# A change to a kernel

A Trainium2 kernel in raw Bass. Each change is traced through the code before it is run; then its result is given, and at the end why.

## The inputs

From the reference program:

~~~python
kernel_name = 'mk_adj_resnorm_d1_adj_r2_4d28b4'
_drawn_inputs = setup_inputs
def setup_inputs(seed: int=0):
    np.random.seed(seed)
    _w = jnp.asarray
    def _rec_inputs():
        import jax
        import jax.numpy as jnp
        _gk = jax.random.key(seed)
        x = -0.0002928 + 1 * jax.random.normal(jax.random.fold_in(_gk, 1), (8, 1024, 256), jnp.float32)
        _a = jax.random.bernoulli(jax.random.fold_in(_gk, 2), 0.0078125, (8, 1024, 1024))
        adj = _a
        return (x, adj)
    x, adj = _rec_inputs()
    def _L0_gnn_setup():
        import jax, jax.numpy as jnp
        import numpy as np
        QUERY_DIM = 256
        HEADS = 4
        DIM_HEAD = 64
        INNER = HEADS * DIM_HEAD
        B, N = (4, 1024)
        key = jax.random.key(seed)
        ks = jax.random.split(key, 6)
        s = 1.0 / np.sqrt(QUERY_DIM)
        x = jax.random.normal(ks[0], (B, N, QUERY_DIM), dtype=jnp.float32)
        adjacency_mask = jax.random.randint(ks[1], (B, N, N), 0, 2) > 0
        Wq = jax.random.normal(ks[2], (QUERY_DIM, INNER), dtype=jnp.float32) * s
        Wk = jax.random.normal(ks[3], (QUERY_DIM, INNER), dtype=jnp.float32) * s
        Wv = jax.random.normal(ks[4], (QUERY_DIM, INNER), dtype=jnp.float32) * s
        Wo = jax.random.normal(ks[5], (INNER, QUERY_DIM), dtype=jnp.float32) * (1.0 / np.sqrt(INNER))
        bo = jnp.zeros((QUERY_DIM,), dtype=jnp.float32)
        return {'x': x, 'adjacency_mask': adjacency_mask, 'Wq': Wq, 'Wk': Wk, 'Wv': Wv, 'Wo': Wo, 'bo': bo}
    _L0_gnn_all = _L0_gnn_setup()
    _L0_gnn_in = {k: v for k, v in _L0_gnn_all.items() if k in ('Wq', 'Wk', 'Wv', 'Wo', 'bo')}
    del _L0_gnn_all
    return {'x': x, 'adj': adj, 'L0_gnn_Wq': _L0_gnn_in['Wq'], 'L0_gnn_Wk': _L0_gnn_in['Wk'], 'L0_gnn_Wv': _L0_gnn_in['Wv'], 'L0_gnn_Wo': _L0_gnn_in['Wo'], 'L0_gnn_bo': _L0_gnn_in['bo']}
def setup_inputs(seed=0):
    import zlib
    import numpy as np
    out = dict(_drawn_inputs(seed))
    spreads = {'L0_gnn_bo': (0.0, 0.1)}
    factors = {}
    for name, (base, spread) in spreads.items():
        noise = np.random.default_rng([zlib.crc32(name.encode()), seed]).standard_normal(out[name].shape)
        drawn = base * np.exp(spread * noise) if base else spread * noise
        out[name] = jnp.asarray(drawn.astype(out[name].dtype))
    for name, factor in factors.items():
        out[name] = (out[name] * factor).astype(out[name].dtype)
    return out
~~~

## The kernel

This version passes the check below. Parts that the changes do not touch are left out, as marked.

~~~python
from contextlib import ExitStack
import concourse.bass as bass
from concourse import mybir
F32 = mybir.dt.float32
F32R = mybir.dt.float32r
BF16 = mybir.dt.bfloat16
U8 = mybir.dt.uint8
ALU = mybir.AluOpType
ACT = mybir.ActivationFunctionType
AX_X = mybir.AxisListType.X
P = 128
HALF = 512
COLUMNS = (slice(0, 64), slice(64, 128))
BIG = 2.0 ** 80
BATCHES = 8
EPS = 1e-5
def phase_order(pp, first=False, last=False):
    end = last and pp == 1
    extra = {
        0: {1: [("prj", 1), ("prj", 2)], 2: [("split", 0)], 3: [("v", 2), ("v", 3)], 5: [("o", 0), ("prj", 3)], 6: [("conv", 0)],
            7: [("o", 1), ("prj_early", 0), ("split", 1)]},
        1: {0: [("conv", 1)], 1: [("prj", 1), ("prj", 2)], 2: [("dev", 0)], 3: [("o", 2), ("o", 3)], 4: [("conv", 2)],
            5: [("prj", 3), ("prj_early", 0), ("dev", 1), ("scale", 0)], 6: [("scale", 2), ("conv", 3)],
            7: [("v", 0), ("v", 1), ("scale", 4), ("scale", 6)]},
    }[pp]
    after = {0: {6: [("st", 0)]}, 1: {0: [("st", 1)], 1: [("agg", 0)], 4: [("st", 2), ("st", 3)], 5: [("agg", 1)]}}[pp]
    if first:
        extra = {0: [("conv", 3)], 1: [("prj", 0), ("prj", 1), ("prj", 2), ("split_w", 0)], 3: [("v", 3)], 5: [("prj", 3), ("split", 0)],
                 6: [("conv", 0)], 7: [("prj_early", 0), ("split", 1)]}
        after = {}
    if end:
        extra = {1: [("o", 2), ("o", 3)], 2: [("dev", 0)], 3: [("dev", 1)], 4: [("scale", 0), ("scale", 2)], 5: [("scale", 4), ("scale", 6)]}
        after = {0: [("st", 1)], 1: [("agg", 0)], 2: [("st", 2), ("st", 3), ("agg", 1)]}
    blocks = []
    for n in range(8):
        order = [("mt", 0), ("max", (-1, 0)), ("max", (-1, 1))] if first and n == 0 else []
        if n == 0:
            attention = [("att_before", 6), ("att_before", 7)]
        elif end and n > 4:
            attention = [("att", n - 1)]
        else:
            attention = [("att", n - 2), ("att", n - 1)] if n % 2 == 0 else []
        if end and n == 7:
            order += [("s", (n, 0)), ("s", (n, 1)), ("norm_own", 0)] + attention
        else:
            order += [("max", (n, 0)), ("s", (n, 0)), ("s", (n, 1)), ("max", (n, 1))]
            if n % 4 == 1:
                order.append(("norm", n // 4))
            order += attention
        if n % 4 == 0:
            order.append(("raw", 0 if n else 1))
        order += after.get(n, [])
        if n % 4 == row_sums_at(end):
            order.append(("l", 0 if n > 4 else 1))
        items = extra.get(n, [])
        if n % 4 == 3 and not (end and n == 7):
            place = len([kind for kind, _ in items if kind == "o"])
            items = items[:place] + [("mt", n // 4 + 1)] + items[place:]
        order += items
        blocks.append(order)
    return blocks
def row_sums_at(end):
    return 1 if end else 2
ORDERS = [phase_order(0), phase_order(1)]
FIRST_ORDER = phase_order(0, first=True)
LAST_ORDERS = [phase_order(0, last=True), phase_order(1, last=True)]
def blocks_of(b, pp):
    if b == pp == 0:
        return FIRST_ORDER
    return (LAST_ORDERS if b == BATCHES - 1 else ORDERS)[pp]
def steps_of(b, pp):
    return [step for block in blocks_of(b, pp) for step in block]
PROLOGUE = [("prj", 0), ("prj", 1), ("max", (3, 0)), ("keep", 0), ("keep", 1), ("conv", 1), ("max", (4, 0)), ("prj", 2), ("keep", 2), ("max", (5, 0)),
            ("max", (6, 0)), ("prj", 3), ("keep", 3), ("max", (3, 1)), ("max", (4, 1)), ("conv", 2), ("v", 0), ("max", (5, 1)),
            ("v", 1), ("max", (6, 1)), ("v", 2)]
FIRST_MAXIMA = [(n - 3, a) for kind, (n, a) in [step for step in PROLOGUE if step[0] == "max"]]
UNITS = ((0, 0), (1, 0), (1, 1), (0, 1))
BANKS_OF = {"s": 2, "max": 2, "prj": 1, "prj_early": 1, "mt": 1, "v": 1, "o": 1, "l": 1, "norm": 1, "norm_own": 1}
class BankRing:
    def __init__(self, banks):
        self.banks, self.n, self.held = banks, 0, [None] * len(banks)
    def skip(self, kind):
        self.n += BANKS_OF.get(kind, 0)
    def take(self, kind, idx, b, pp):
        got = []
        for part in range(BANKS_OF[kind]):
            k = self.n % len(self.banks)
            got.append((self.banks[k], self.held[k]))
            self.held[k] = (kind, (*idx, part) if BANKS_OF[kind] == 2 else idx, b, pp)
            self.n += 1
        return got
def masked_attention_residual_norm(nc, xt, x, adj, adjt, wq, wk, wv, wo, bo, out):
    B, N, D = x.shape
    H = 4
    DH = D // H
    PAIRS = H // 2
    T = N // P
    KT = D // P
    SCALE = DH ** -0.5
    RING = 4
    WARM = 9
    assert B == BATCHES and T == 8 and KT == 2 and DH == 64 and PAIRS == 2 and N == 2 * HALF
    xt_v = xt.rearrange("b (k p) n -> b p k n", p=P)
    x_v = x.rearrange("b (t p) d -> b p t d", p=P)
    out_v = out.rearrange("b (t p) d -> b p t d", p=P)
    adj_v = adj.rearrange("b (c t p) n -> b c p t n", p=P, t=2)
    adjt_v = adjt.rearrange("b (c t p) n -> b c p t n", p=P, t=2)
    w_v = [w.rearrange("(k p) n -> p k n", p=P) for w in (wq, wk, wv, wo)]
    with ExitStack() as ctx:
        def sb(name, shape, dt=F32):
            return ctx.enter_context(nc.sbuf_tensor(name, shape, dt))
        def psum(name, shape):
            return ctx.enter_context(nc.psum_tensor(name, shape, F32))
        def sem(name):
            return ctx.enter_context(nc.semaphore(name))
        w_sb = [sb(f"w{n}", [P, KT, D]) for n in ("q", "k", "v", "o")]
        bias_row = sb("bias_row", [P, D])
        ident = sb("ident", [P, P])
        ones = sb("ones", [P, DH])
        eps = sb("eps", [P, 1])
        two = sb("two", [P, 1])
        sel = sb("sel", [P, P], F32R)
        sel_col = sb("sel_col", [P, 1])
        sel_t = sb("sel_t", [P, T // 2])
        place = sb("place", [P, T // 2])
        place_t = sb("place_t", [P, T // 2, 2])
        mrow = sb("mrow", [P, 2, HALF], F32R)
        xt_sb = sb("xt_sb", [P, KT, N])
        x_parts = [sb(f"x_{part}", [P, KT, N], F32R) for part in ("hi", "lo")]
        w_parts = [[sb(f"w{n}_{part}", [P, KT, D], F32R) for part in ("hi", "lo")] for n in ("q", "k", "v")]
        adj_u8 = [sb(f"adj_u8_{i}", [P, 2, N], U8) for i in range(3)]
        mask_n = sb("mask_n", [P, T, N], BF16)
        mask_t = sb("mask_t", [P, T, N], U8)
        staged = [sb(f"staged{i}", [P, 4, N], F32R) for i in range(2)]
        hi = [[t[:, 0], t[:, 2]] for t in staged]
        lo = [[t[:, 1], t[:, 3]] for t in staged]
        plain = sb("plain", [P, 2, N])
        v_sb = sb("v_sb", [P, T, D])
        probs = [sb(f"probs{i}", [P, 2, 2, HALF]) for i in range(RING)]
        psums = sb("psums", [P, 2, 2, HALF])
        raw = sb("raw", [P, 2, HALF])
        ot = sb("ot", [P, PAIRS, N])
        sums = sb("sums", [P, N])
        rsum = sb("rsum", [P, N])
        y = sb("y", [P, T, D])
        mx = sb("mx", [P, T, 2, 2])
        m = sb("m", [P, P])
        stats = sb("stats", [P, T, 6])
        mv = sb("mv", [P, T, 2])
        near = sb("near", [P, T])
        var = sb("var", [P, T])
        newton_t = sb("newton_t", [P, T])
        rstd = sb("rstd", [P, T])
        shift = sb("shift", [P, T])
        all_banks = [psum(f"ps{i}", [P, HALF]) for i in range(7)]
        ot_ps = psum("ot_ps", [P, HALF])
        names = ("wq_in wk_in wv_in wo_in bias_in xt_first wq2_in wk2_in xt0_in xt1_in adj_in0 adj_in1 adj_in2 mask0_in mask1_in mask2_in mask3_in x0_in x1_in out0_st out1_st w_pool "
                 "ident_set const_set sel_set st_full pv_done ot_out max_full mt_full prj_full prj_out v_full l_full o_full "
                 "masked max_red m_done mrow_done lo_done n_done half_done l_copied r_near newton weighed y_sum y_stat y_aggr "
                 "pair_done xh_done xl_done wh_done wl_done y_rstd y_tail tail_done y_done p_ready hi_done v_ready conv near_done sum_done xb_done")
        S = {n: sem(n) for n in names.split()}
        w_in = [S["wq_in"], S["wk_in"], S["wv_in"], S["wo_in"]]
        xt_in = [S["xt0_in"], S["xt1_in"]]
        adj_in = [S[f"adj_in{i}"] for i in range(3)]
        mask_in = [S[f"mask{c}_in"] for c in range(4)]
        x_in, out_st = [S["x0_in"], S["x1_in"]], [S["out0_st"], S["out1_st"]]
        def n_unit(s, n, a, h):
            return s * 32 + (4 * n + 2 * a + h + 1)
        def n_tile(s, n):
            return s * T + (n + 1)
        def n_max(s, i, a, h):
            if s == 0 and i < T // 2:
                return 2 * FIRST_MAXIMA.index((i, a)) + h + 1
            return s * 32 + (4 * i + 2 * a + h + 1)
        def n_half(s, f):
            return s * 2 + (f + 1)
        def n_sum(s, n):
            return s * 14 + (n // 4) * 7 + (n % 4) * 2 + 1
        def n_prj(s, k):
            return s * 4 + (k + 1)
        def n_four(b, c):
            return b * 4 + (c + 1)
        def max_of(s, n):
            return s + (n + 5) // T, (n + 5) % T
        def block_before(s, n):
            return (s, n - RING) if n >= RING else (s - 1, n - RING + T)
        def bank_free(kind, idx, b, pp):
            s = b * 2 + pp
            if kind == "s":
                return S["p_ready"], n_unit(s, *idx)
            if kind == "max":
                n, a, h = idx
                return S["max_red"], n_max(*max_of(s, n), a, h)
            if kind == "mt":
                return S["mrow_done"], n_half(s, idx)
            if kind == "prj":
                return S["prj_out"], n_prj(s + 1, idx)
            if kind == "prj_early":
                return S["prj_out"], n_prj(s + 2, idx)
            if kind == "v":
                return S["v_ready"], n_four(b + 1 if pp else b, idx)
            if kind == "l":
                return S["l_copied"], n_half(s - idx, idx)
            if kind == "norm":
                return S["n_done"], n_half(s - 1, idx)
            if kind == "norm_own":
                return S["n_done"], n_half(s, idx)
            return S["y_sum"], n_four(b - 1, idx)
        def present(kind, idx, pp, first, last):
            if kind == "prj":
                return not last or pp == 0
            if kind == "prj_early":
                return not last
            if kind == "mt":
                return not (last and pp == 1 and idx == 2)
            if kind == "max":
                return not (last and pp == 1 and idx[0] >= 3)
            if kind == "v":
                return not (last and pp == 1)
            if kind in ("att_before", "norm") or kind in ("l", "raw") and idx == 1:
                return not (first and pp == 0)
            if kind == "split":
                return not last
            if kind in ("o", "st", "agg", "dev", "scale"):
                return not first
            return True
        def drive(body):
            for b in range(B):
                body(b, b % 2, b == 0, b == B - 1)
        block = ctx.enter_context(nc.Block())
        @block.sync
        def _(sp):
            def load_adj(b, c):
                n = n_four(b, c) - 1
                if n >= 3:
                    sp.wait_ge(S["conv"], n - 2)
                sp.dma_start(adj_u8[n % 3][:], adj_v[b, c]).then_inc(adj_in[n % 3], 16)
            def load_mask(b, c):
                if b > 0:
                    sp.wait_ge(S["masked"], n_unit(b * 2 - 1, 4 + c, 1, 1))
                sp.dma_start(mask_t[:, 2 * c:2 * c + 2], adjt_v[b, c]).then_inc(mask_in[c], 16)
            def load_xt(b, f):
                if b == 1:
                    sp.wait_ge(S["prj_full"], n_prj(1, 2 * f + 1))
                    sp.wait_ge(S["v_full"], n_four(0, 2 * f + 1))
                elif b > 1:
                    sp.wait_ge(S["xl_done"], n_half(b - 2, f))
                fs = slice(f * HALF, (f + 1) * HALF)
                sp.dma_start(xt_sb[:, :, fs], xt_v[b][:, :, fs]).then_inc(xt_in[f], 16)
            def store(b, f):
                sp.wait_ge(S["y_done"], b * T + (T // 2) * (f + 1))
                h = slice(f * T // 2, (f + 1) * T // 2)
                sp.dma_start(out_v[b][:, h], y[:, h]).then_inc(out_st[f], 16)
            def load_x(b, f):
                if b > 0:
                    store(b - 1, f)
                    sp.wait_ge(out_st[f], b * 16)
                h = slice(f * T // 2, (f + 1) * T // 2)
                sp.dma_start(y[:, h], x_v[b][:, h]).then_inc(x_in[f], 16)
            def body(b, par, first, last):
                if first:
                    load_xt(1, 1)
                if not last:
                    for c in range(1 if first else 0, 3):
                        load_adj(b + 1, c)
                if b + 2 < B:
# ... lines 267 to 298 left out
            for c in range(4):
                if c < 2:
                    sp.wait_ge(S["y_done"], (B - 1) * T + 2 * c + 2)
                else:
                    sp.wait_ge(S["tail_done"], 2 * c - 2)
                h = slice(2 * c, 2 * c + 2)
# ... lines 305 to 308 left out
        def _(pe):
            ring = BankRing(all_banks)
            def take(kind, idx, b, pp):
                banks = []
                for bank, before in ring.take(kind, idx, b, pp):
                    if before is not None:
                        pe.wait_ge(*bank_free(*before))
                    banks.append(bank)
                return banks
# ... lines 318 to 332 left out
            def attend_tile(s, n, a):
                pp, j, f = s % 2, 2 * (n % 4) + a, n // 4
                if j == 0 and s + f > 0:
                    pe.wait_ge(S["ot_out"], n_half(s, f) - 1)
                if a == 0 and pp == 0 and f == 0:
                    pe.wait_ge(S["v_ready"], n_four(s // 2, n))
                pe.wait_ge(S["p_ready"], n_unit(s, n, a, 1))
                for h in range(2):
                    c = (pp * 2 + h) * DH
                    last = nc.tensor.matmul(ot_ps[h * DH:(h + 1) * DH], v_sb[:, j, c:c + DH], probs[n % RING][:, h, a],
                                            start=(j == 0), stop=(j == T - 1))
                return last
            def attend(s, n):
                attend_tile(s, n, 0)
                attend_tile(s, n, 1).then_inc(S["pv_done"], 1)
            def maxima(s, i, a, banks):
                r = s % 2
                if i == 0:
                    pe.wait_ge(S["hi_done"], n_prj(s, 1 + a))
                if i == T // 2:
                    pe.wait_ge(S["hi_done"], n_prj(s, 3))
                for h in range(2):
                    own = slice(h * DH, (h + 1) * DH)
                    nc.tensor.matmul(banks[h][:], hi[r][0][own, i * P:(i + 1) * P], hi[r][1][own, a * HALF:(a + 1) * HALF],
                                     start=True, stop=True).then_inc(S["max_full"], 1)
            def rows(s, f, bank):
                pe.wait_ge(S["m_done"], n_half(s, f) * 2)
                nc.tensor.matmul(bank[:, 0:P], m[:], ident[:], start=True, stop=True).then_inc(S["mt_full"], 1)
            def first_project(pp, k, bank, late=None):
                which, f = UNITS[k]
                for kt in range(KT):
                    if kt and late is not None:
                        pe.wait_ge(late, 16)
                    for half in COLUMNS:
                        last = nc.tensor.matmul(bank[half], w_sb[which][:, kt, pp * P + half.start:pp * P + half.stop],
                                                xt_sb[:, kt, f * HALF:(f + 1) * HALF], start=(kt == 0), stop=(kt == KT - 1))
                last.then_inc(S["prj_full"], 1)
# ... lines 370 to 382 left out
            def values(c, bank):
                xh, xl = x_parts
                wh, wl = w_parts[2]
                terms = ((xh, wh), (xh, wl), (xl, wh))
                for t in range(2):
                    j = 2 * c + t
                    for n, (tokens, weights) in enumerate(terms):
                        for kt in range(KT):
                            last = nc.tensor.matmul(bank[:, t * D:(t + 1) * D], tokens[:, kt, j * P:(j + 1) * P], weights[:, kt, :],
                                                    start=(n == kt == 0), stop=(n == 2 and kt == KT - 1))
                last.then_inc(S["v_full"], 1)
            def first_values(c, bank):
                for t in range(2):
                    j = 2 * c + t
                    for kt in range(KT):
                        for half in COLUMNS:
                            last = nc.tensor.matmul(bank[half, t * D:(t + 1) * D], xt_sb[:, kt, j * P + half.start:j * P + half.stop],
                                                    w_sb[2][:, kt, :], start=(kt == 0), stop=(kt == KT - 1))
                last.then_inc(S["v_full"], 1)
            def row_sums(s, f, bank):
                pe.wait_ge(S["sum_done"], n_sum(s, 4 * f + 3))
                for h in range(2):
                    last = nc.tensor.matmul(bank[h * DH:(h + 1) * DH, :], ones[:], psums[:, h, f], start=True, stop=True)
                last.then_inc(S["l_full"], 1)
            def output(c, bank):
                for t in range(2):
                    i = 2 * c + t
                    for kt in range(KT):
                        for half in COLUMNS:
                            last = nc.tensor.matmul(bank[half, t * D:(t + 1) * D], ot[:, kt, i * P + half.start:i * P + half.stop],
                                                    w_sb[3][:, kt, :], start=(kt == 0), stop=(kt == KT - 1))
                last.then_inc(S["o_full"], 1)
            def body(b, par, first, last):
                for pp in range(2):
                    s = b * 2 + pp
                    for kind, idx in steps_of(b, pp):
# ... lines 419 to 433 left out
                        if kind == "s":
                            scores(s, *idx, banks)
                        elif kind == "max":
                            maxima(*max_of(s, idx[0]), idx[1], banks)
                        elif kind == "mt":
# ... lines 439 to 460 left out
            for kind, idx in PROLOGUE:
# ... lines 462 to 464 left out
                if kind == "prj":
                    if idx == 1:
                        pe.wait_ge(S["wk_in"], 16)
                    if idx == 2:
                        pe.wait_ge(xt_in[1], 16)
                    first_project(0, idx, banks[0], xt_in[0] if idx == 0 else None)
                elif kind == "v":
                    if idx == 0:
                        pe.wait_ge(S["wv_in"], 16)
                    first_values(idx, banks[0])
                else:
                    maxima(0, idx[0] - 3, idx[1], banks)
            pe.wait_ge(S["wo_in"], 16)
# ... lines 478 to 480 left out
            drive(body)
            end = 2 * B - 1
            sums_at = [take("l", 1, B, 0)[0][:, 0:HALF // 2] for _ in range(2)]
            def add_sums(part, start=False, stop=False):
                for c in range(2):
                    for h in range(2):
                        last = nc.tensor.matmul(sums_at[c][h * DH:(h + 1) * DH], ones[:], part[:, h, c * HALF // 2:(c + 1) * HALF // 2],
                                                start=start, stop=stop)
                    if stop:
                        last.then_inc(S["l_full"], 1)
            attend_tile(end, T - 1, 0)
            add_sums(probs[(T - 1) % RING][:, :, 0], start=True)
            pe.wait_ge(S["p_ready"], n_unit(end, T - 1, 1, 1))
            add_sums(probs[(T - 1) % RING][:, :, 1])
            bank, = take("o", 0, B, 0)
            pe.wait_ge(S["n_done"], n_half(end, 0))
            output(0, bank)
            pe.wait_ge(S["sum_done"], n_sum(end, 5))
            add_sums(psums[:, :, 1])
            pe.wait_ge(S["pair_done"], 1)
            add_sums(psums[:, :, 0], stop=True)
            attend_tile(end, T - 1, 1).then_inc(S["pv_done"], 1)
            for c in range(1, 4):
                bank, = take("o", c, B, 0)
# ... lines 505 to 508 left out
        def _(dve):
            ring = BankRing(all_banks)
            def mask(s, n, a, banks):
                j, f = 2 * (n % 4) + a, n // 4
                if s % 2 == 0 and f == 0 and a == 0:
                    dve.wait_ge(mask_in[n], 16 * (s // 2 + 1))
                for h in range(2):
                    dve.wait_ge(S["st_full"], n_unit(s, n, a, h))
                    nc.vector.scalar_tensor_tensor(out=banks[h][:], in0=mask_t[:, j, f * HALF:(f + 1) * HALF], scalar=-1.0, in1=banks[h][:],
                                                   op0=ALU.add, op1=ALU.add).then_inc(S["masked"], 1)
            def sum_pair():
                both = probs[6 % RING]
                dve.wait_ge(S["l_full"], n_half(2 * B - 1, 0))
                nc.vector.tensor_tensor(out=psums[:, :, 0], in0=both[:, :, 0], in1=both[:, :, 1], op=ALU.add).then_inc(S["pair_done"], 1)
            def maxima(s, i, a, banks):
# ... lines 524 to 526 left out
                for h in range(2):
                    dve.wait_ge(S["max_full"], n_max(s, i, a, h))
                    nc.vector.tensor_tensor_reduce(
                        out=banks[h][:], in0=banks[h][:], in1=mask_n[:, i, a * HALF:(a + 1) * HALF], scale=1.0,
                        scalar=-3.0e38, op0=ALU.add, op1=ALU.max, accum_out=mx[:, i, h, a:a + 1]).then_inc(S["max_red"], 1)
                if i % 4 == 3 and a == 1:
                    f = i // 4
# ... lines 534 to 536 left out
                    for at in (0, DH):
                        nc.vector.tensor_reduce(m[:, at:at + T], mx[:, 4 * f:4 * f + 4], AX_X, ALU.max).then_inc(S["m_done"], 1)
            def rows(s, f, bank):
                dve.wait_ge(S["mt_full"], n_half(s, f))
                rows = slice(0, DH + T)
                nc.vector.tensor_tensor(out=mrow[rows, f % 2].rearrange("p (t q) -> p t q", q=P),
                                        in0=bank[rows, 0:P].rearrange("p (a q) -> p a q", a=1).to_broadcast([DH + T, T // 2, P]),
                                        in1=place[rows].to_broadcast([DH + T, T // 2, P]),
                                        op=ALU.mult).then_inc(S["mrow_done"], 1)
            def normalise(s, f, bank):
                if s >= 2:
                    dve.wait_ge(S["o_full"], n_four(s // 2 - 1, 2 * f + 1))
                dve.wait_ge(S["weighed"], n_half(s, f))
                dve.wait_ge(S["newton"], n_half(s, f) * 2)
                nc.vector.tensor_tensor(out=ot[:, s % 2, f * HALF:(f + 1) * HALF], in0=bank[:], in1=raw[:, f], op=ALU.mult).then_inc(S["n_done"], 1)
            def residual(b, c, bank):
                dve.wait_ge(S["xb_done"], b * 2 + c // 2 + 1)
                dve.wait_ge(S["o_full"], n_four(b, c))
                ys = y[:, 2 * c:2 * c + 2, :]
                nc.vector.tensor_tensor(out=ys, in0=bank[:].rearrange("p (t d) -> p t d", t=2), in1=ys,
                                        op=ALU.add).then_inc(S["y_sum"], 1)
            def statistics(b, c):
                dve.wait_ge(S["y_sum"], n_four(b, c))
                for t in range(2 * c, 2 * c + 2):
                    nc.vector.bn_stats(stats[:, t, :], y[:, t, :]).then_inc(S["y_stat"], 1)
            def aggregate(b, tiles):
                dve.wait_ge(S["y_stat"], b * T + tiles.stop)
                for t in range(T)[tiles]:
                    nc.vector.bn_aggr(mv[:, t, :], stats[:, t, :]).then_inc(S["y_aggr"], 1)
            def finish(tiles, count):
                def link(n):
                    dve.wait_ge(S["y_tail"], count * 4 + n)
                v, r, t = var[:, tiles], near[:, tiles], newton_t[:, tiles]
                nc.vector.tensor_scalar(v, mv[:, tiles, 1], EPS, None, ALU.add).then_inc(S["y_tail"], 1)
                dve.wait_ge(S["near_done"], 4 * B + 2 * count)
                nc.vector.tensor_tensor(out=t, in0=r, in1=r, op=ALU.mult).then_inc(S["y_tail"], 1)
                link(2)
                nc.vector.scalar_tensor_tensor(out=t, in0=t, scalar=-0.5, in1=v, op0=ALU.mult, op1=ALU.mult).then_inc(S["y_tail"], 1)
                link(3)
                nc.vector.scalar_tensor_tensor(out=rstd[:, tiles], in0=t, scalar=1.5, in1=r, op0=ALU.add, op1=ALU.mult).then_inc(S["y_tail"], 1)
                link(4)
            def scale(tiles):
                for t in range(T)[tiles]:
                    nc.vector.tensor_scalar(y[:, t, :], y[:, t, :], mv[:, t, 0:1], rstd[:, t:t + 1],
                                            ALU.subtract, ALU.mult).then_inc(S["tail_done"], 1)
            def body(b, par, first, last):
                for pp in range(2):
                    s = b * 2 + pp
                    for kind, idx in steps_of(b, pp):
                        if not present(kind, idx, pp, first, last):
                            ring.skip(kind)
                            continue
                        banks = [bank for bank, _ in ring.take(kind, idx, b, pp)] if kind in BANKS_OF else []
                        if kind == "s":
                            mask(s, *idx, banks)
                        elif kind == "max":
                            maxima(*max_of(s, idx[0]), idx[1], banks)
                        elif kind == "mt":
# ... lines 595 to 612 left out
            nc.vector.tensor_reduce(sel_col[:], sel_t[:], AX_X, ALU.add).then_inc(S["sel_set"], 1)
            nc.vector.tensor_reduce(place[:], place_t[:], AX_X, ALU.add).then_inc(S["sel_set"], 1)
            dve.wait_ge(S["sel_set"], 4)
            nc.vector.tensor_copy(sel[:], sel_col[:].to_broadcast([P, P])).then_inc(S["sel_set"], 1)
            nc.vector.tensor_scalar(place[:], place[:], -1.0, None, ALU.mult).then_inc(S["sel_set"], 1)
            dve.wait_ge(S["sel_set"], 6)
            for kind, idx in PROLOGUE:
                if kind not in BANKS_OF:
                    continue
                banks = [bank for bank, _ in ring.take(kind, idx, -1, 1)]
                if kind == "max":
                    maxima(0, idx[0] - 3, idx[1], banks)
            drive(body)
# ... lines 626 to 641 left out
            for c in range(1, 4):
                if c > 1:
                    residual(B - 1, c, out_banks[c])
                statistics(B - 1, c)
                aggregate(B - 1, slice(0, 4) if c == 1 else slice(2 * c, 2 * c + 2))
            for c in range(2):
                tiles = slice(T // 2 + 2 * c, T // 2 + 2 * c + 2)
# ... lines 649 to 651 left out
        def _(act):
            ring = BankRing(all_banks)
            def convert(b, c):
                n = n_four(b, c) - 1
                act.wait_ge(adj_in[n % 3], 16 * (n // 3 + 1))
                if b > 0:
                    act.wait_ge(S["max_red"], n_max(b * 2 - 1, 2 * c + 1, 1, 1))
                nc.scalar.activation(mask_n[:, 2 * c:2 * c + 2, :], adj_u8[n % 3][:], ACT.Copy, bias=-1.0, scale=1.0).then_inc(S["conv"], 1)
            def exp(s, n, a, banks):
                if a == 0 and s * T + n >= RING:
                    before = block_before(s, n)
                    act.wait_ge(S["pv_done"], n_tile(*before))
                    act.wait_ge(S["sum_done"], n_sum(*before))
                for h in range(2):
                    act.wait_ge(S["masked"], n_unit(s, n, a, h))
                    nc.scalar.activation(probs[n % RING][:, h, a], banks[h][:], ACT.Exp, scale=SCALE * BIG).then_inc(S["p_ready"], 1)
            def split_tokens(b, f):
                fs = slice(f * HALF, (f + 1) * HALF)
                act.wait_ge(xt_in[f], 16 * b + 16)
                if b > 1:
                    act.wait_ge(S["prj_full"], n_prj(b * 2 - 1, 2 * f + 1))
                    act.wait_ge(S["v_full"], n_four(b - 1, 2 * f + 1))
                nc.scalar.copy(x_parts[0][:, :, fs], xt_sb[:, :, fs]).then_inc(S["xh_done"], 1)
            def split_weights():
                for n, late in enumerate(("wq2_in", "wk2_in", "wv_in")):
                    act.wait_ge(S[late], 16)
                    nc.scalar.copy(w_parts[n][0][:], w_sb[n][:]).then_inc(S["wh_done"], 1)
            def complement(count, queries, place):
                act.wait_ge(S["newton"], count * 2 - 1)
                nc.scalar.activation(place, sums[:, queries], ACT.Identity, bias=two[:, 0:1], scale=-1.0).then_inc(S["newton"], 1)
            def near_reciprocal(count, queries):
                nc.scalar.activation(rsum[:, queries], sums[:, queries], ACT.Ln).then_inc(S["r_near"], 1)
                act.wait_ge(S["r_near"], count * 2 - 1)
                nc.scalar.activation(rsum[:, queries], rsum[:, queries], ACT.Exp, scale=-1.0).then_inc(S["r_near"], 1)
            def high_part(s, k, bank):
                which, f = UNITS[k]
                act.wait_ge(S["prj_full"], n_prj(s, k))
                nc.scalar.activation(hi[s % 2][which][:, f * HALF:(f + 1) * HALF], bank[:], ACT.Copy,
                                     scale=1.0 if which else 1.0 / BIG).then_inc(S["hi_done"], 1)
            def rounded_part(s, k):
                which, f = UNITS[k]
                fs = slice(f * HALF, (f + 1) * HALF)
                act.wait_ge(S["prj_out"], n_prj(s, k))
                nc.scalar.copy(hi[s % 2][which][:, fs], plain[:, which, fs]).then_inc(S["hi_done"], 1)
            def whole_part(s, k, bank):
                which, f = UNITS[k]
                act.wait_ge(S["prj_full"], n_prj(s, k))
                if s > 0:
                    act.wait_ge(S["lo_done"], n_prj(s - 1, k))
                nc.scalar.activation(plain[:, which, f * HALF:(f + 1) * HALF], bank[:], ACT.Copy,
                                     scale=1.0 if which else 1.0 / BIG).then_inc(S["prj_out"], 1)
            def values(b, c, bank):
                act.wait_ge(S["v_full"], n_four(b, c))
                if b > 0:
                    act.wait_ge(S["pv_done"], n_tile(b * 2 - 1, 4 + c))
                nc.scalar.copy(v_sb[:, 2 * c:2 * c + 2, :], bank[:].rearrange("p (t d) -> p t d", t=2)).then_inc(S["v_ready"], 1)
            def attention(s, f):
                act.wait_ge(S["pv_done"], n_tile(s, 4 * f + 3))
                if s > 0:
                    act.wait_ge(S["n_done"], n_half(s - 1, f))
                nc.scalar.copy(raw[:, f], ot_ps[:]).then_inc(S["ot_out"], 1)
            def row_sums(s, f, bank):
                fs = slice(f * HALF, (f + 1) * HALF)
                act.wait_ge(S["l_full"], n_half(s, f))
                if s > 0:
                    act.wait_ge(S["n_done"], n_half(s - 1, f))
                nc.scalar.copy(sums[:, fs], bank[:]).then_inc(S["l_copied"], 1)
                act.wait_ge(S["l_copied"], n_half(s, f))
                near_reciprocal(n_half(s, f), fs)
            def deviation(b, tiles, count):
                act.wait_ge(S["y_aggr"], b * T + tiles.stop)
                nc.scalar.activation(near[:, tiles], mv[:, tiles, 1], ACT.Ln, bias=eps[:, 0:1], scale=1.0).then_inc(S["near_done"], 1)
                act.wait_ge(S["near_done"], count * 2 - 1)
                nc.scalar.activation(near[:, tiles], near[:, tiles], ACT.Exp, scale=-0.5).then_inc(S["near_done"], 1)
            def scale(b, tiles):
                if tiles.start % 4 == 0:
                    act.wait_ge(S["y_rstd"], n_half(b, tiles.start // 4) * 7)
                for t in range(T)[tiles]:
                    nc.scalar.activation(y[:, t, :], y[:, t, :], ACT.Identity, bias=shift[:, t:t + 1],
                                         scale=rstd[:, t:t + 1]).then_inc(S["y_done"], 1)
            def body(b, par, first, last):
                for pp in range(2):
                    s = b * 2 + pp
                    for kind, idx in steps_of(b, pp):
# ... lines 736 to 741 left out
                        if not present(kind, idx, pp, first, last):
                            ring.skip(kind)
                            continue
                        taken = ring.take(kind, idx, b, pp) if kind in BANKS_OF else []
                        banks = [bank for bank, _ in taken]
                        if kind == "split_w":
# ... lines 748 to 750 left out
                        elif kind in ("norm", "norm_own"):
                            act.wait_ge(*bank_free(*taken[0][1]))
                            complement(n_half(s - 1 if kind == "norm" else s, idx), slice(idx * HALF, (idx + 1) * HALF), banks[0][:])
                        elif kind == "s":
                            exp(s, *idx, banks)
                        elif kind == "raw":
                            attention(s - idx, idx)
                        elif kind in ("prj", "prj_early"):
                            target = s + 1 if kind == "prj" else s + 2
                            whole_part(target, idx, banks[0])
                            rounded_part(target, idx)
# ... lines 762 to 803 left out
        def _(pool):
# ... lines 805 to 813 left out
            def ratio(count, queries):
                l, r = sums[:, queries], rsum[:, queries]
                pool.wait_ge(S["r_near"], count * 2)
                nc.gpsimd.tensor_tensor(out=l, in0=l, in1=r, op=ALU.mult).then_inc(S["newton"], 1)
            def weigh(s, f):
                pool.wait_ge(S["ot_out"], n_half(s, f))
                nc.gpsimd.tensor_tensor(out=raw[:, f], in0=raw[:, f], in1=rsum[:, f * HALF:(f + 1) * HALF], op=ALU.mult).then_inc(S["weighed"], 1)
            def exact(count, queries):
                l, r = sums[:, queries], rsum[:, queries]
                pool.wait_ge(S["newton"], count * 2)
                nc.gpsimd.tensor_tensor(out=r, in0=r, in1=l, op=ALU.mult).then_inc(S["weighed"], 1)
            def low_tokens(b, f):
                fs = slice(f * HALF, (f + 1) * HALF)
                pool.wait_ge(S["xh_done"], n_half(b - 1, f))
                nc.gpsimd.tensor_tensor(out=x_parts[1][:, :, fs], in0=xt_sb[:, :, fs], in1=x_parts[0][:, :, fs].bitcast(F32),
                                        op=ALU.subtract).then_inc(S["xl_done"], 1)
            def low_weights():
                for n in range(3):
                    pool.wait_ge(S["wh_done"], n + 1)
                    nc.gpsimd.tensor_tensor(out=w_parts[n][1][:], in0=w_sb[n][:], in1=w_parts[n][0][:].bitcast(F32),
                                            op=ALU.subtract).then_inc(S["wl_done"], 1)
            def low_part(s, k):
                (which, f) = UNITS[k]
                fs = slice(f * HALF, (f + 1) * HALF)
                pool.wait_ge(S["hi_done"], n_prj(s, k))
                pool.wait_ge(S["prj_out"], n_prj(s, k))
                nc.gpsimd.tensor_tensor(out=lo[s % 2][which][:, fs], in0=plain[:, which, fs], in1=hi[s % 2][which][:, fs].bitcast(F32),
                                        op=ALU.subtract).then_inc(S["lo_done"], 1)
            def sum_tile(s, n, a):
                f, both = n // 4, probs[n % RING]
                pool.wait_ge(S["p_ready"], n_unit(s, n, a, 1))
                if n % 4 == 0:
                    if a == 0:
                        return
                    if s > 0:
                        pool.wait_ge(S["l_full"], n_half(s - 1, f))
                    nc.gpsimd.tensor_tensor(out=psums[:, :, f], in0=both[:, :, 0], in1=both[:, :, 1], op=ALU.add).then_inc(S["sum_done"], 1)
                    return
                pool.wait_ge(S["sum_done"], n_sum(s, n - 1) + a)
                nc.gpsimd.tensor_tensor(out=psums[:, :, f], in0=psums[:, :, f], in1=both[:, :, a], op=ALU.add).then_inc(S["sum_done"], 1)
            def add_bias(b, f):
                h = slice(f * T // 2, (f + 1) * T // 2)
                pool.wait_ge([S["x0_in"], S["x1_in"]][f], b * 16 + 16)
                nc.gpsimd.tensor_tensor(out=y[:, h], in0=y[:, h], in1=bias_row[:].rearrange("p (a d) -> p a d", a=1).to_broadcast([P, T // 2, D]),
                                        op=ALU.add).then_inc(S["xb_done"], 1)
            def deviation(b, f):
                h, count = slice(f * T // 2, (f + 1) * T // 2), n_half(b, f)
                def link(n):
                    pool.wait_ge(S["y_rstd"], (count - 1) * 7 + n)
# ... lines 863 to 875 left out
            def body(b, par, first, last):
                for pp in range(2):
                    s = b * 2 + pp
                    for n, block in enumerate(blocks_of(b, pp)):
                        if (pp, n) == (1, 3 if last else 4) and not first:
                            deviation(b - 1, 0)
                        if (pp, n) == (1, 4 if last else 6) and not first:
                            deviation(b - 1, 1)
                        summed = not (last and pp == 1 and n > 5)
                        f = 0 if n > 4 else 1
                        queries = slice(f * HALF, (f + 1) * HALF)
                        if summed:
                            sum_tile(s, n, 0)
                        if n % 4 == row_sums_at(last and pp == 1) and s - f >= 0:
                            ratio(n_half(s - f, f), queries)
                        if summed:
                            sum_tile(s, n, 1)
                        for kind, idx in block:
# ... lines 894 to 901 left out
                            elif kind == "split_w":
                                low_weights()
                        if n % 4 == row_sums_at(last and pp == 1) + 1 and s - f >= 0:
                            weigh(s - f, f)
                        if (pp, n) == (0, 3) and not first:
                            add_bias(b - 1, 1)
                        if (pp, n) == (1, 6 if last else 7):
                            add_bias(b, 0)
                if last:
# ... lines 911 to 920 left out
_OUT = ((8, 1024, 256), "float32")
def kernel(x, adj, L0_gnn_Wq, L0_gnn_Wk, L0_gnn_Wv, L0_gnn_Wo, L0_gnn_bo):
# ... lines 923 to 933 left out
    for name, a in sent.items():
        a = _np.ascontiguousarray(a)
        arrays[f"in_{name}_dram"] = a
        args.append(nc.dram_tensor(f"in_{name}_dram", a.shape, _mybir.dt.from_np(a.dtype), kind="ExternalInput").ap())
    args.append(nc.dram_tensor("out_0_dram", _OUT[0], _mybir.dt.from_np(_np.dtype(_OUT[1])), kind="ExternalOutput").ap())
# ... lines 939 to 942 left out
~~~

## The check

Each version is built for the chip and then run in the instruction-level simulator with its race detector on. The run must end, and the outputs must be finite and agree with the reference within bounds. A version can fail by a data race, a semaphore race, a deadlock, NaN or inf, wrong values, a read of memory that it has not written, or a refusal by the build. The simulator fills memory that was never written with NaN and refuses most reads of bytes that still belong to an earlier tile.

## Change 1, to the kernel above

~~~diff
--- before.py
+++ after.py
@@ -44,7 +44,7 @@
             order += [("s", (n, 0)), ("s", (n, 1)), ("norm_own", 0)] + attention
         else:
             order += [("max", (n, 0)), ("s", (n, 0)), ("s", (n, 1)), ("max", (n, 1))]
-            if n % 4 == 1:
+            if n % 4 == 2:
                 order.append(("norm", n // 4))
             order += attention
         if n % 4 == 0:
@@ -54,7 +54,7 @@
             order.append(("l", 0 if n > 4 else 1))
         items = extra.get(n, [])
         if n % 4 == 3 and not (end and n == 7):
-            place = len([kind for kind, _ in items if kind == "o"])
+            place = max(1, len([kind for kind, _ in items if kind == "o"])) if items else 0
             items = items[:place] + [("mt", n // 4 + 1)] + items[place:]
         order += items
         blocks.append(order)
~~~

### Trace

1. The diff, hunk by hunk.
 - Hunk 1 moves `("norm", n // 4)` from blocks 1 and 5 to blocks 2 and 6. It touches one ring bank, `sums`, `raw`, `ot`, and the semaphores `newton`, `weighed` and `n_done`.
 - Hunk 2 puts `("mt", n // 4 + 1)` after the first item when the block has items. It touches a ring bank, `m`, `mrow`, `mt_full` and `mrow_done`.

2. Hunk 2, lists.
 - pp 0, n=3: v2, mt1, v3.
 - pp 1, n=7: v0, mt2, v1.
 - First phase: v3, mt1 at n=3; prj_early, mt2, split at n=7.
 - End, n=3: dev, mt1.
 - Lists that already start with "o" keep their place.

 All engines build their rings from the same lists, so bank numbers stay equal. Does mt still precede its consumer? The scores that need half 1 start in block 4, and those of the next phase in its block 0; mt stays in block 3 or 7. Its input is ready: `max_of` gives i=7 at n=2 and i=3 at n=6, both earlier.

3. Can v0 ahead of mt2 block anything? ACT `values` waits for `pv_done` of tile 4 of this phase, and that attention is issued in block 6. PE does not need mt2 to get there. In the first phase, prj_early's bank is released by `prj_out` from `whole_part`, whose `lo_done` wait concerns the previous projection, again independent of mt2. No cycle appears in the printed lines. The `scores` and `project` bodies are partly left out.

4. Hunk 1, bank. In block 2, eight bank parts (max, s, s, max) precede norm, as in block 1 before. The holder seven takes back is part 1 of `max (2,0)`, and ACT waits for its `max_red` through `bank_free(*taken[0][1])`. DVE issues that reduction before `normalise`. This closes.

5. Hunk 1, `raw`, `sums` and `ot`.
 - `attention(s, 0)` at n=4 waits for `n_done` n_half(s-1,0), now produced in block 2.
 - `attention(s, 1)` in the next block 0 waits for the one from block 6.
 - `row_sums(s, 0)` in block 6 waits for n_half(s-1,0).
 - `normalise` waits for `o_full` of chunks 1 and 3. Those steps are o1 at pp 0 n=7 and o3 at pp 1 n=3, or n=1 at the end, all ahead of the normalise that needs them.

 No deadlock here.

6. Hunk 1, `newton`, ordinary phase. For count c, `ratio` brings it to 2c-1 and `complement` to 2c. In block 2 the list is norm, attention, then l (idx 1). ACT therefore issues complement(2s-1), then row_sums and near_reciprocal for count 2s. ScalarE is strict FIFO, and Pool's ratio(2s) waits for `S["r_near"], count * 2`, which comes after the complement. Block 6 is alike: norm 1, then l 0. Increments alternate properly.

7. Is that also so in the last phase? `row_sums_at(end)` returns 1, so there `l` stays in blocks 1 and 5 while norm is now in 2 and 6. Before, both were in block 1 with norm ahead. Take s = 15:
 - Count for (14,0) is 29 and for (14,1) is 30.
 - `newton` is 57 once ratio(29) ran in phase 14.
 - ACT block 1: l idx 1 runs `row_sums(14, 1)`, and near_reciprocal brings `r_near` to 60.
 - Pool block 1: `ratio(30)` waits for `r_near` 60, multiplies, and increments `newton` to 58.
 - ACT block 2: after the four exps, `complement(29)` waits for `newton` 57, already true, writes the bank, and increments.
 - DVE block 2: `dve.wait_ge(S["newton"], n_half(s, f) * 2)` with (14,0) waits for 58.

8. Does anything hold ratio(30) behind complement(29)? Pool's waits are `r_near` 60 and earlier `p_ready` and `sum_done` values of block 1. None comes from an ACT instruction of block 2. So value 58 can be reached by Pool's ratio(30) or by ACT's complement(29), with no order between them. DVE's other waits, `weighed` 29 and `o_full`, do not involve the complement.

9. Consequence. DVE may pass at 58 and read `in0=bank[:]` while ACT has yet to write 2 - sums there, a data race on that PSUM bank and stale factors. The likely schedule makes ratio first, since ACT still has block 2's exps ahead of complement.

10. Block 6 repeats it: complement(30) for (14,1) against ratio(31), which Pool issues in block 5 after l idx 0. `normalise(14, 1)` waits for 60, which ratio(31) can supply.

11. Weighing. The rest closes on the printed waits. The `newton` fault is present on every schedule: two engines increment it unordered and one wait can be met by either. The race on the complement's bank follows from that wait being passed early, and wrong values after that. The forecast is a semaphore race on `newton` in the last phase, with a data race as the nearest alternative.

Verdict before the run: it fails with a semaphore race (chance of passing: 3 in 100).

### Result

The version failed with a semaphore race.

~~~text
SemaphoreRace: DVE (I-9043) waits for semaphore $144 newton >= 58, which can be met by Pool (I-12759) (incremented it to 58) and also by Activation (I-11446) (incremented it to 59): on hardware the wait may pass after either.
~~~

## Trying a fix

Steps 7 and 8 found this: I-9043 is `normalise(14, 0)` waiting for 58, I-12759 Pool's `ratio(30)`, I-11446 the late `complement(29)`. The norm step must precede `l` in every phase; tying its block to `row_sums_at(end)` also mends step 10's block 6.

~~~diff
--- before.py
+++ after.py
@@ -45,5 +45,5 @@
         else:
             order += [("max", (n, 0)), ("s", (n, 0)), ("s", (n, 1)), ("max", (n, 1))]
-            if n % 4 == 2:
+            if n % 4 == row_sums_at(end):
                 order.append(("norm", n // 4))
             order += attention
~~~

Ordinary phases keep norm in blocks 2 and 6, directly ahead of `l`; the last phase has it in blocks 1 and 5. There `complement(29)` precedes the reciprocal that `ratio(30)` needs, so only the complement can supply 58, and likewise 60. Bank totals stay equal. The remaining risk is a left-out wait in the ordinary phases or around the moved `mt`, which the first fault may have hidden; the printed waits all close, so passing is likely. Chance of passing: 88 in 100.

The patched version passed the check.

The pass confirms that order at block 1 and block 5 of the last phase; the patched version was not run on a chip. It cures the fault and gives up the move of `norm` in that phase only. No run tested hunk 2 alone. The forecast's "directly ahead of `l`" is false: the attention steps stand between them, and in block 6 of `pp` 0 mostly also `("st", 0)`.

## Why change 1 failed

The message shows the rule: an increment that a wait did not count must be ordered after that wait, or after the increments that it counted. `complement(29)` was ordered after neither DVE's wait for 58 nor `ratio(30)`.

Before the change the last phase kept `norm` ahead of `l` in one block. ScalarE is strict FIFO, and `ratio` waits for `r_near`, which ACT increments only after it has issued the complement. That order protected the wait.

A chip would be harmed: DVE could read `in0=bank[:]` before ACT writes it. The Trainium skill's PSUM page also lists ScalarE and VectorE on one bank and quadrant at once as a collision (not run).

The trace in hindsight. The forecast was right. Steps 7 and 8 decided it, and both hold. Step 4's holder, part 1 of `max (2,0)`, recounts correctly: the seventh part back of eight. Step 9's guess that `ratio` comes first matches the run. The block 6 repeat in step 10 follows from the code but was not reported. Step 1 is loose on hunk 2: in block 3 of an ordinary `pp` 1 `mt` stays behind both "o" items, not behind the first, as step 2 implies. Step 3 leaned on `scores` and `project`, whose bodies are left out whole, not partly; the patched version keeps hunk 2's `mt` placement and passes, which settles that doubt for the check. The bank race of step 9 was not reported either, and the patched version passes without it.

To carry over. When a step moves within a generated schedule, check every phase variant: where two engines increment one semaphore, each increment that a wait does not count must be ordered after that wait or after the increments that it counted, also in the variant where the partner step sits elsewhere.
